# A change to a kernel

A Trainium2 kernel in raw Bass. Each change is traced through the code before it is run; then its result is given, and at the end why.

## The inputs

From the reference program:

~~~python
kernel_name = 'mk_decoder_postln_d1_seqx_r8_5a9664'
~~~

The reference program's inputs, by name, type and shape:

~~~text
x: float32 [64, 64, 128]
ctx_1024: float32 [64, 64, 128]
L0_attn_mask: bool [4, 256]
L0_attn_W_qk: float32 [128, 1024]
L0_attn_W_v: float32 [128, 128]
L0_attn_W_out: float32 [128, 128]
L0_attn_b_out: float32 [128]
L0_attn_conv: float32 [8, 21]
L0_xattn_w_igate: float32 [4, 384]
L0_xattn_b_igate: float32 [4]
L0_xattn_w_fgate: float32 [4, 384]
L0_xattn_b_fgate: float32 [4]
L0_xattn_ln_weight: float32 [128]
L0_ffn_shared_up: float32 [1, 128, 512]
L0_ffn_shared_down: float32 [1, 512, 128]
L0_ffn_routed_up: float32 [8, 128, 512]
L0_ffn_routed_down: float32 [8, 512, 128]
L0_ffn_router_w: float32 [128, 8]
~~~

## The kernel

This version passes the check below. Parts that the changes do not touch are left out, as marked.

~~~python
import concourse.bass as bass
from concourse import mybir
from contextlib import ExitStack
F32 = mybir.dt.float32
F32R = mybir.dt.float32r
BF16 = mybir.dt.bfloat16
I32 = mybir.dt.int32
ALU = mybir.AluOpType
ACT = mybir.ActivationFunctionType
AX = mybir.AxisListType
P = 128
B, S, D = 64, 64, 128
NT = B * S // P
GT = 4
NG = NT // GT
W = GT * P
H, DQ = 8, 64
# ... lines 18 to 20 left out
FF, E = 512, 8
# ... lines 22 to 28 left out
RT = 2 * GT
# ... lines 30 to 34 left out
        self.eng, self.sem, self.base, self.n = eng, sem, 0, 0
# ... lines 36 to 39 left out
    def start(self, base):
        self.base, self.n = base, 0
# ... lines 42 to 44 left out
def spread(ap, shape):
    return ap.unsqueeze(len(shape) - 1).broadcast_to(shape)
def decoder_layer(nc, x, ctx_in, w_qk, w_v, w_out, b_out, conv, w_ig, b_ig, w_fg, b_fg, ln_w,
                  sh_up, sh_down, ro_up, ro_down, router_w, out):
    es = ExitStack()
    def sb(name, shape, dt=F32):
# ... lines 51 to 57 stand in the diff
    conv_pad = nc.dram_tensor("conv_pad", (H, P), F32, kind="Internal").ap()
    slots = nc.dram_tensor("slots", (E * REG + SLOT_TILES * P, ROW), F32, kind="Internal").ap()
    routed = nc.dram_tensor("routed", (2 * B * S + DUMP * P, D), F32, kind="Internal").ap()
    tkr = sb("tkr", [P, NT, ROW])
    tok = tkr[:, :, 0:D]
    x2T = sb("x2T", [P, NT * P])
    wup = sb("wup", [P, E * FF])
    wdn = sb("wdn", [P, E * FC * D])
    sup = sb("sup", [P, FF])
    sdn = sb("sdn", [P, FC, D])
    ident = sb("ident", [P, P])
# ... lines 69 to 71 left out
    causal = sb("causal", [P, NH * S], BF16)
    eps = sb("eps", [P, 1])
# ... lines 74 to 81 stand in the diff
    cin = sb("cin", [H, 2 * MAXPOS + 1])
    bias = sb("bias", [P, H, S])
    gw = sb("gw", [2 * NH, 3 * D])
# ... lines 85 to 89 left out
    lnw = sb("lnw", [P, D])
    rw = sb("rw", [P, E])
# ... lines 92 to 102 stand in the diff
    rden = sb("rden", [P, GT, H])
    o = sb("o", [P, D])
    oT = sb("oT", [P, P])
    res = sb("res", [P, GT, D])
    stats = sb("stats", [P, GT, 6])
    mv = sb("mv", [P, GT, 2])
    lnv = sb("lnv", [P, GT])
# ... lines 110 to 116 stand in the diff
    vals = [sb(f"vals{n}", [P, GT, NH, DH + 1]) for n in range(2)]
    fpre = sb("fpre", [P, P])
# ... lines 119 to 125 left out
    keep_s = sb("keep_s", [P, 2, S])
    drop_s = sb("drop_s", [P, 2, S])
# ... lines 128 to 181 left out
    shT = [qblk[a][:, :, :, :].rearrange("p n h s -> p (n h s)").rearrange("p (c w) -> p c w", w=W) for a in range(2)]
    NX = 8
    xr = [zbuf[:, n * ROW:(n + 1) * ROW] for n in range(NX)]
    yr = [zbuf[:, NX * ROW + n * D:NX * ROW + (n + 1) * D] for n in range(4)]
    xrT = cT[0][:, 0:2 * P].rearrange("p (a d) -> p a d", a=2)
    wst = prob[:, 0:2, :]
# ... lines 188 to 195 stand in the diff
    rstd1_ok x2_ok bsteps x2T_ps lg_ps lg_ok lmax_ok lexp_ok tokb_ok lnd_ok fl_ps hlw_ok
    tk_ok x2e_ok shift_ok rsteps hotb_ok rank_ps rk_ok slot_ok cnt_ok toff_ok st_pad iota_ok
# ... lines 198 to 204 left out
    def g4(t):
        return bass.ds(t, GT)
# ... lines 207 to 217 left out
    block = es.enter_context(nc.Block())
    @block.sync
    def _(sp):
        def load_x(g):
            r = slice(g * GT, g * GT + GT)
            if g > 0:
# ... lines 224 to 231 stand in the diff
                         (bf[:, :], bass.AP(tensor=b_fg.tensor, offset=0, ap=[[0, P // NH], [1, NH], [1, 1]])),
                         (rw[:, :], router_w),
                         (lnw[:, :], bass.AP(tensor=ln_w.tensor, offset=0, ap=[[0, P], [1, D]]))):
# ... lines 235 to 238 left out
        sp.dma_start(hankel, bass.AP(tensor=conv_pad.tensor, offset=0, ap=[[1, S], [P, H], [1, S]])).then_inc(s["ld_hank"], 16)
        for g in range(1, NG):
            load_x(g)
        sp.wait_ge(s["pre_ok"], 1)
        for n in range(SLOT_TILES // DUMP):
            rows = slice(E * REG + n * DUMP * P, E * REG + (n + 1) * DUMP * P)
# ... lines 245 to 251 stand in the diff
            if g > 0:
                sp.wait_ge(s["cT_ps"], g)
            sp.dma_start(cs[:, :, :], ctx_tok[:, g * GT:g * GT + GT, :]).then_inc(s["cs_ok"], 16)
        def second_copy(g):
            r = slice(g * GT, g * GT + GT)
            sp.wait_ge(s["x2_ok"], GT * g + GT)
            if g > 0:
                sp.wait_ge(s["tk_ok"], 16 * g)
            sp.dma_start(tk1[:, r, 0:D], tok[:, r, :]).then_inc(s["tk_ok"], 16)
# ... lines 261 to 266 stand in the diff
                context(g + 5)
        sp.wait_ge(s["cnt_ok"], 1)
# ... lines 269 to 286 left out
        for g in range(NG):
# ... lines 288 to 290 left out
            for k, y in enumerate((y0, y1)):
                sp.dma_start(y[:, r, :], routed[k * B * S:(k + 1) * B * S, :].rearrange("(p t) d -> p t d", t=NT)[:, r, :])\
                    .then_inc(ld_y[g], 16)
        for g in range(NG):
            r = slice(g * GT, g * GT + GT)
# ... lines 296 to 299 left out
    @block.gpsimd
    def _(pool):
# ... lines 302 to 311 stand in the diff
        st(pool.tensor_copy(identb[:, :], ident[:, :]))
        st(pool.memset(flip[:, :], 0.0))
        st(pool.affine_select(out=flip[:, :].rearrange("p (a s) -> p a s", a=2), in_=flip[:, :].rearrange("p (a s) -> p a s", a=2),
                              compare_op=ALU.not_equal, fill=1.0, base=1 - S, pattern=[[0, 2], [1, S]], channel_multiplier=1))
        st(pool.memset(causal[:, :], 0.0))
        for a in range(2):
            v = causal[a * S:(a + 1) * S, :].rearrange("p (h s) -> p h s", h=NH)
            st(pool.affine_select(out=v, in_=v, compare_op=ALU.is_ge, fill=-BIG, base=0,
                                  pattern=[[0, NH], [1, S]], channel_multiplier=-1))
# ... lines 321 to 328 stand in the diff
            st(pool.affine_select(out=v, in_=v, compare_op=ALU.is_ge, fill=0.0, base=-h * DH, pattern=[[0, DH]], channel_multiplier=1))
            st(pool.affine_select(out=v, in_=v, compare_op=ALU.is_ge, fill=0.0, base=(h + 1) * DH - 1, pattern=[[0, DH]], channel_multiplier=-1))
        st(pool.tensor_tensor(cen[:, :], cen[:, :], ident[:, :], ALU.add))
        st(pool.iota(io_e[:, :], [[-1, E]], base=E, channel_multiplier=0, allow_small_or_imprecise_dtypes=True))
        st(pool.iota(io_128[:, :], [[P, NT]], base=0, channel_multiplier=0, allow_small_or_imprecise_dtypes=True))
        st(pool.iota(io_reg[:, :], [[REG, E]], base=0, channel_multiplier=0, allow_small_or_imprecise_dtypes=True))
# ... lines 335 to 358 stand in the diff
                pool.wait_ge(s["res1_ok"], g)
            pool.tensor_tensor(hlw[:, :, :].rearrange("p (k h) d -> p k (h d)", k=GT),
                               hst[g % 2][:, :, :].rearrange("p (k h) d -> p k (h d)", k=GT),
                               lnw[:, :].unsqueeze(1).broadcast_to([P, GT, D]), ALU.mult).then_inc(s["hlw_ok"], 1)
# ... lines 363 to 369 left out
        pool.wait_ge(s["s_ps"], NT)
        pool.iota(tk1[:, :, :].bitcast(I32)[:, :, DEST], [[1, NT]], base=B * S, channel_multiplier=NT).then_inc(s["iota_ok"], 1)
# ... lines 372 to 378 left out
        with pool.Fori(0, SLOT_TILES // NX) as i:
            for n in range(NX):
                pause(pool, s["y_ok"], NX * i + n + 1, s["passed_pool"])
                pool.indirect_dma_start(routed, bass.IndirectOffsetOnAxis(ap=xr[n][:, :].bitcast(I32)[:, DEST:DEST + 1], axis=0),
# ... lines 383 to 400 stand in the diff
        def pT_evac(g, k):
            act.wait_ge(s["pT_ps"], GT * g + k + 1)
# ... lines 403 to 409 stand in the diff
            act.wait_ge(ln_sem, count)
            act.activation(r_out, ln_out, ACT.Exp, scale=-0.5).then_inc(r_sem, 1)
        def v_evac(g, first):
            act.wait_ge(s["v_ps"], g + 1)
            if not first:
                act.wait_ge(s["av_ps"], GT * g)
            for half in range(2):
                r = slice(half * S, half * S + S)
                act.activation(vblk[r, :, half, 0:DV], bank[7][r, :].rearrange("p (n d) -> p n d", d=DV),
                               ACT.Copy).then_inc(s["v_ok"], 1)
        def turned_x(g):
            act.wait_ge(s["x1T_ps"], g + 1)
            act.activation(xTp[g % 2][:, :], x_bank(g)[:, :], ACT.Copy).then_inc(s["x1T_ok"], 1)
        def turned_ctx(g):
            act.wait_ge(s["cT_ps"], g + 1)
            act.activation(cT[g % 2][:, :], c_bank(g)[:, :], ACT.Copy).then_inc(s["cT_ok"], 1)
        def queries(g, h):
            r = slice(h * DH, (h + 1) * DH)
            act.activation(qblk[g % 2][r, :, h, :], x_bank(g)[r, :].rearrange("p (n s) -> p n s", s=S),
                           ACT.Copy).then_inc(s["qblk_ok"], 1)
        def values(g):
            act.wait_ge(s["vc_ps"], g + 1)
            act.activation(vals[g % 2][:, :, :, 0:DH], c_bank(g)[:, :].rearrange("p (k h d) -> p k h d", k=GT, h=NH),
                           ACT.Copy).then_inc(s["vals_ok"], 1)
        def gates(g):
            act.wait_ge(s["g_ps"], g + 1)
            act.activation(flog[:, :], bank[7][:, 0:P], ACT.Abs, bias=bf[:, 0:1]).then_inc(s["fabs_ok"], 1)
            act.activation(fpre[:, :], bank[7][:, 0:P], ACT.Identity, bias=bf[:, 0:1])
            act.wait_ge(s["fabs_ok"], g + 1)
            act.activation(flog[:, :], flog[:, :], ACT.Exp, scale=-1.0).then_inc(s["fexp_ok"], 1)
            act.wait_ge(s["fexp_ok"], g + 1)
            act.activation(flog[:, :], flog[:, :], ACT.Ln, bias=1.0).then_inc(s["flog_ok"], 1)
        def maxima(g):
            act.wait_ge(s["mrow_ok"], g + 1)
            act.activation(emx[:, :], mrow[:, :], ACT.Exp, scale=-1.0).then_inc(s["emx_ok"], 1)
# ... lines 445 to 521 stand in the diff
            act.wait_ge(s["x2T_ps"], g + 1)
            act.activation(x2T[:, g * W:(g + 1) * W], bank[2][:, :], ACT.Copy).then_inc(s["x2e_ok"], 1)
# ... lines 524 to 526 left out
        def floors(g):
            act.wait_ge(s["fl_ps"], g + 1)
            act.activation(floor[g % 2][:, :, :], bank[7][:, 2 * P:3 * P].rearrange("p (k r) -> p k r", k=GT)[:, :, 0:NH],
                           ACT.Copy).then_inc(s["floor_ok"], 1)
# ... lines 531 to 535 left out
        def heads_keep(g):
# ... lines 537 to 539 left out
            for j in range(2):
                act.activation(hst[g % 2][:, 8 * j:8 * j + 8, :], heads_of(j), ACT.Copy).then_inc(s["h_ok"], 1)
        def squares(g):
            for j in range(2):
                act.activation(hsq[:, 8 * j:8 * j + 8, :], heads_of(j), ACT.Square).then_inc(s["hsq_ok"], 1)
            act.activation(nsq[:, :], nrm[:, :, :].rearrange("p k h -> p (k h)"), ACT.Square, scale=LN_EPS ** 0.5,
                           bias=neps[:, 0:1]).then_inc(s["nsq_ok"], 1)
        def rsqrt_h(g):
# ... lines 548 to 550 left out
            act.activation(hrs[:, :], hln[:, :], ACT.Exp, scale=-0.5).then_inc(s["hrs_ok"], 1)
        def rsqrt_x(g):
            rsqrt(s["mv1_ok"], GT * g + GT, mv[:, :, 1], lnv[:, :], s["lnv1_ok"], rstd[:, :], s["rstd1_ok"], g + 1)
        def group_b(g):
            now, before, last = 0 <= g < NG, 0 <= g - 1 < NG, 0 <= g - 2 < NG
# ... lines 556 to 621 left out
        def last_rstd(g):
            r = slice(g * GT, g * GT + GT)
            act.wait_ge(s["mv2_ok"], GT * g + GT)
            act.activation(lnf[:, r], mvf[:, r, 1], ACT.Ln, bias=eps[:, 0:1]).then_inc(s["lnv2_ok"], 1)
            act.wait_ge(s["lnv2_ok"], g + 1)
            act.activation(rstdf[:, r], lnf[:, r], ACT.Exp, scale=-0.5).then_inc(s["rstd2_ok"], 1)
        def last_act(g):
            act.wait_ge(s["shift_ok"], min(g + 1, NG - 1))
            for t in range(g * GT, g * GT + A_TILES[g][0]):
                m = act.activation(fin[:, t, :], total(t), ACT.Identity, scale=rstdf[:, t:t + 1], bias=shift[:, t:t + 1])
# ... lines 632 to 637 left out
        last_act(NG - 1)
# ... lines 639 to 702 stand in the diff
        def prob_turn(g, k):
            pe.wait_ge(s["exp_ok"], GT * g + k + 1)
            pe.wait_ge(s["pT_ok"], GT * g + k + 1)
            for j in range(4):
                m = pe.transpose(bank[6][:, j * P:(j + 1) * P], prob[:, k, j * P:(j + 1) * P], ident[:, :])
# ... lines 708 to 776 stand in the diff
            pe.wait_ge(s["cs_ok"], 16 * (g + 1))
            for k in range(GT):
                m = pe.transpose(c_bank(g)[:, k * P:(k + 1) * P], cs[:, k, :], ident[:, :])
            m.then_inc(s["cT_ps"], 1)
        def turn_x(g):
            if g > 0:
                pe.wait_ge(s["qblk_ok"], NH * g)
            pe.wait_ge(s["x1_ok"], GT * g + GT)
            for k in range(GT):
                m = pe.transpose(x_bank(g)[:, k * P:(k + 1) * P], tok[:, g * GT + k, :], ident[:, :])
            m.then_inc(s["x1T_ps"], 1)
        def centred(g):
            for k in range(GT):
                m = mm(c_bank(g)[:, k * P:(k + 1) * P], cT[g % 2][:, k * P:(k + 1) * P], cen[:, :], start=True, stop=True)
            m.then_inc(s["vc_ps"], 1)
        def gates(g):
# ... lines 793 to 796 left out
            for ty in range(2):
                for n, src in enumerate((xTp[g % 2], cT[g % 2])):
                    for k in range(GT):
# ... lines 800 to 815 stand in the diff
        def qk(g, k):
# ... lines 817 to 861 left out
        def ranks(r):
# ... lines 863 to 866 left out
            mm(bank[2][:, RT * E:2 * RT * E], onesb[:, :], hb, start=True, stop=True).then_inc(s["rank_ps"], 1)
        def group_b(g):
            now, last = 0 <= g < NG, 0 <= g - 2 < NG
# ... lines 870 to 891 left out
            if last:
                router(g - 2)
            if second:
# ... lines 895 to 901 stand in the diff
        def sh_up_mm(g):
            for c in range(FC):
                if g >= 1:
                    pe.wait_ge(s["sh_ok"], FC * (g - 1) + c + 1)
                mm(bank[SH_BANK[c]][:, :], sup[:, c * P:(c + 1) * P], x2T[:, g * W:(g + 1) * W],
# ... lines 907 to 937 left out
        def turn(t, n, i):
# ... lines 939 to 941 left out
            pe.transpose(bank[n % 2][:, 0:P], xr[n % NX][:, 0:D], ident[:, :]).then_inc(s["xr_ps"], 1)
# ... lines 943 to 977 left out
        def sums(g):
# ... lines 979 to 981 left out
            mm(bank[FIN_BANK[g]][:, :], ident[:, :], y1[:, r, :], start=False, stop=True, skip_group_check=True).then_inc(s["tot_ps"], 1)
# ... lines 983 to 987 left out
        pe.wait_ge(s["ld_wup"], 16)
# ... lines 989 to 1001 left out
    def _(dve):
        tt, tsc, stt = dve.tensor_tensor, dve.tensor_scalar, dve.scalar_tensor_tensor
        dve.sem_inc(s["res_ok"], GT)
        dve.sem_inc(s["pT_ok"], 1)
        st = Steps(dve, s["vsteps"])
        dve.wait_ge(s["ld_conv"], 16)
        lo = S - 1 - MAXPOS
        nn = 2 * MAXPOS + 1
        dve.tensor_copy(cpad[:, lo:lo + nn], cin[:, :]).then_inc(s["cpad_ok"], 1)
        dve.tensor_copy(cpad[:, 0:lo], cin[:, 0:1].broadcast_to([H, lo])).then_inc(s["cpad_ok"], 1)
        dve.tensor_copy(cpad[:, lo + nn:P], cin[:, nn - 1:nn].broadcast_to([H, P - lo - nn])).then_inc(s["cpad_ok"], 1)
        st(dve.memset(eps[:, :], LN_EPS))
        st(dve.memset(onesb[:, :], 1.0))
        st(dve.memset(one8[:, :], 1.0))
# ... lines 1016 to 1025 stand in the diff
        st(dve.memset(keep_s[:, :, 0], 0.0))
        st(dve.memset(drop_s[:, :, :], 0.0))
        st(dve.memset(drop_s[:, :, 0], -BIG))
        st(dve.memset(neps[:, :], LN_EPS ** 0.5 * 1e-6))
        st(dve.memset(segm[:, :, :], 1.0))
# ... lines 1031 to 1037 stand in the diff
        dve.wait_ge(s["gwT_ps"], 1)
        st(dve.tensor_copy(gwT[:, :, :], bank[6][:, 0:24].rearrange("p (a b) -> p a b", a=3)))
        st(tt(gwT[:, 1, :], gwT[:, 1, :], gwT[:, 2, :], ALU.add))
        for n in range(2):
            for ty, cols in ((0, NH), (1, 0)):
                st(dve.tensor_copy(wg[n][:, ty, :].rearrange("p (j h) -> p j h", h=NH),
                                   gwT[:, n, cols:cols + NH].unsqueeze(1).broadcast_to([P, HR // NH, NH])))
        dve.wait_ge(s["const_p"], 3)
        st(dve.tensor_reduce(row[:, :], ident[:, :].rearrange("p (k r) -> p r k", k=GT)[:, 0:2 * NH, :], AX.X, ALU.add))
        st(dve.tensor_reduce(a_mul[:, :], row[:, 0:NH], AX.X, ALU.add))
        st(dve.tensor_reduce(a_add[:, :], row[:, NH:2 * NH], AX.X, ALU.add))
        st(tsc(a_add[:, :], a_add[:, :], -1.0, None, ALU.mult))
        dve.sem_inc(s["gw_ok"], 1)
        def layernorm(g, mv_sem, rstd_sem, src, dst, done):
            dve.wait_ge(rstd_sem, g + 1)
            for k in range(GT):
                tsc(dst[:, k, :], src[:, k, :], mv[:, k, 0:1], rstd[:, k:k + 1],
                    ALU.subtract, ALU.mult).then_inc(done, 1)
# ... lines 1056 to 1067 stand in the diff
        def residual(g, k):
# ... lines 1069 to 1081 stand in the diff
        ist = Steps(dve, s["igsteps"])
        I_STEPS = 4
        def front(g):
            ist.start(g * I_STEPS)
            dve.wait_ge(s["flog_ok"], g + 1)
            ist(stt(logf[:, :], fpre[:, :], 0.0, flog[:, :], ALU.min, ALU.subtract))
            ist(dve.tensor_tensor_scan(cumf[:, :], keep_s[:, :, :].rearrange("p a s -> p (a s)"), logf[:, :], 0.0,
                                       ALU.mult, ALU.add))
            ist(stt(arow[:, :], bank[7][:, P:2 * P], bi[:, 0:1], cumf[:, :], ALU.add, ALU.subtract))
            if g > 0:
                dve.wait_ge(s["rh_ok"], NH * g)
            ist(dve.tensor_tensor_scan(amax[:, :], drop_s[:, :, :].rearrange("p a s -> p (a s)"), arow[:, :], -BIG,
                                       ALU.add, ALU.max))
# ... lines 1095 to 1125 stand in the diff
        def score(g, k):
# ... lines 1127 to 1130 left out
            stt(cmat[:, k % 2, :], bank[3 + k % 2][:, 0:256], DH ** -0.5, decay[:, k % 2, :],
                ALU.mult, ALU.mult).then_inc(s["c_ok"], 1)
        def normaliser(g):
# ... lines 1134 to 1141 left out
            stt(nrm[:, :, :], floor[g % 2][:, :, :], 1e11, nrm[:, :, :], ALU.min, ALU.max).then_inc(s["nrm_ok"], 1)
# ... lines 1143 to 1147 left out
        def variance(g):
# ... lines 1149 to 1151 left out
            stt(hva[:, :], hva[:, :], 1.0 / DH, nsq[:, :], ALU.mult, ALU.add).then_inc(s["hva_ok"], 1)
        def residual_b(g):
            dve.wait_ge(s["hrs_ok"], g + 1)
            dve.wait_ge(s["hlw_ok"], g + 1)
            tt(hlw[:, :, :], hlw[:, :, :], spread(hrs[:, :], [P, GT * NH, DH]), ALU.mult).then_inc(s["hn_ok"], 1)
            dve.wait_ge(s["hn_ok"], g + 1)
            h3 = hlw[:, :, :].rearrange("p (k h) d -> p k (h d)", k=GT)
            tt(res[:, :, :], h3, tok[:, g4(g * GT), :], ALU.add).then_inc(s["res1_ok"], 1)
# ... lines 1160 to 1172 left out
        def route_logits(b):
            dve.wait_ge(s["lg_ok"], 2 * b + 2)
            r(dve.tensor_reduce(m8[:, :], lg[:, :, :], AX.X, ALU.max))
            tt(lg[:, :, :], lg[:, :, :], spread(m8[:, :], full), ALU.subtract).then_inc(s["lmax_ok"], 1)
        def route_choice(b):
# ... lines 1178 to 1191 left out
            tt(hotb[:, :, :], hot[:, 0, :, :], hot[:, 1, :, :], ALU.add).then_inc(s["hotb_ok"], 1)
# ... lines 1193 to 1208 left out
        def slot_table():
            dve.wait_ge(s["slot_ok"], NR)
            last = cume[0:1, :, RT]
            dve.tensor_copy(padi[:, :], last).then_inc(s["cnt_ok"], 1)
# ... lines 1213 to 1226 left out
        def base(g):
# ... lines 1228 to 1231 left out
            stt(tg, tg, 2.0, bank[4 + g % 2][:, :].rearrange("p (k d) -> p k d", k=GT),
                ALU.mult, ALU.add).then_inc(s["base_ok"], 1)
        def group_b(g):
            now, before, last, after = 0 <= g < NG, 0 <= g - 1 < NG, 0 <= g - 2 < NG, 0 <= g + 1 < NG
# ... lines 1236 to 1269 left out
        dve.wait_ge(s["const_p"], N_TABLES)
# ... lines 1271 to 1292 left out
        def w_out(t, n):
# ... lines 1294 to 1296 left out
            dve.tensor_copy(wst[:, n % 2, :], wup[:, bass.ds(e * FF, FF)]).then_inc(s["wst_ok"], 1)
        def y_out(t, n, times):
# ... lines 1299 to 1301 left out
            tsc(yr[n % 4][:, :], bank[6 + n % 2][:, 0:D], xr[n % NX][:, GATE:GATE + 1], None,
                ALU.mult).then_inc(s["y_ok"], 1)
# ... lines 1304 to 1310 left out
        dve.wait_ge(s["ld_wup"], 16)
# ... lines 1312 to 1334 left out
        def shifts(g):
            r = slice(g * GT, g * GT + GT)
            dve.wait_ge(s["rstd2_ok"], g + 1)
            stt(shift[:, r], mvf[:, r, 0], -1.0, rstdf[:, r], ALU.mult, ALU.mult).then_inc(s["shift_ok"], 1)
# ... lines 1339 to 1375 left out
~~~

## The check

Each version is built for the chip and then run in the instruction-level simulator with its race detector on. The run must end, and the outputs must be finite and agree with the reference within bounds. A version can fail by a data race, a semaphore race, a deadlock, NaN or inf, wrong values, a read of memory that it has not written, or a refusal by the build. The simulator fills memory that was never written with NaN and refuses most reads of bytes that still belong to an earlier tile. The race detector takes semaphore waits and drains, with what follows from them, as order. Queue order serves between TensorE's matmuls and transposes, except in the row-tile case below; on another engine it does not order a compute instruction's write after an earlier compute instruction's read, whatever the distance. It also counts as data races, when nothing orders them, two engines on one PSUM bank and 32-partition quadrant, reads included; two matmuls from different row tiles of one tiling mode into one bank and quadrant; and two Pool instructions in which different Q7 cores both read or both write the same 16 partitions, the cores being counted from each operand's start partition. A wait on an engine's compute instruction covers its earlier compute instructions. Most reads of SBUF or PSUM bytes last written under another tensor's name are refused, padding included.

## Change 1, to the kernel above

~~~diff
--- before.py
+++ after.py
@@ -51,7 +51,9 @@
         return es.enter_context(nc.sbuf_tensor(name, shape, dt))
     def sem(name):
         return es.enter_context(nc.semaphore(name))
-    bank = [es.enter_context(nc.psum_tensor(f"bank{n}", [P, 512], F32)) for n in range(8)]
+    pair = es.enter_context(nc.psum_tensor("pair", [P, 2, 512], F32))
+    bank = [pair[:, n, :] for n in range(2)]
+    bank += [es.enter_context(nc.psum_tensor(f"bank{n}", [P, 512], F32)) for n in range(2, 8)]
     x_tok = x.rearrange("(t a) s d -> (a s) t d", a=2)
     ctx_tok = ctx_in.rearrange("(t a) s d -> (a s) t d", a=2)
     out_tok = out.rearrange("(t a) s d -> (a s) t d", a=2)
@@ -74,8 +76,8 @@
     bout = sb("bout", [P, D])
     wv = sb("wv", [P, D])
     wo = sb("wo", [P, D])
-    pairw_hi = sb("pairw_hi", [P, H, D], F32R)
-    pairw_lo = sb("pairw_lo", [P, H, D], F32R)
+    wq_hi = sb("wq_hi", [P, H, D], F32R)
+    wq_lo = sb("wq_lo", [P, H, D], F32R)
     xT_hi = sb("xT_hi", [P, W], F32R)
     xT_lo = sb("xT_lo", [P, W], F32R)
     cpad = sb("cpad", [H, P])
@@ -92,11 +94,12 @@
     flip = sb("flip", [S, P])
     xT = sb("xT", [P, W])
     zbuf = sb("zbuf", [P, max(H * W, NT * ROW)])
-    z = zbuf[:, 0:H * W].rearrange("p (h w) -> p h w", h=H)
+    z = [a[:, 0:H * W].rearrange("p (h w) -> p h w", h=H) for a in (zbuf, wup)]
     tk1 = zbuf[:, 0:NT * ROW].rearrange("p (t r) -> p t r", r=ROW)
     prob = sb("prob", [P, GT, H * S])
     wqk = prob[:, 0:2, :].rearrange("p a b -> p (a b)")
-    wqkT = prob[:, 2:4, :].rearrange("p a (b c) -> p (a b) c", c=P)
+    wqk_cut = wqk.rearrange("p (w e c d) -> p w c e d", w=2, e=2, c=H // 2)
+    wq_cut = [w[:, :, :].rearrange("p (w c) (e d) -> p w c e d", w=2, e=2) for w in (wq_hi, wq_lo)]
     negmax = sb("negmax", [P, GT, H])
     probT = sb("probT", [P, GT * P])
     vblk = sb("vblk", [P, GT * 8, 2, DV + 1])
@@ -110,7 +113,7 @@
     rstd = sb("rstd", [P, GT])
     cs = sb("cs", [P, GT, D])
     x1T = sb("x1T", [P, W])
-    hankel = x1T[0:S, :].rearrange("p (h s) -> p h s", h=H)
+    hankel = probT[0:S, :].rearrange("p (h s) -> p h s", h=H)
     xTp = [xT, x1T]
     cT = [sb(f"cT{n}", [P, W]) for n in range(2)]
     qblk = [sb(f"qblk{n}", [P, 2 * GT, NH, S]) for n in range(2)]
@@ -188,8 +191,8 @@
     hT = prob[:, 2:4, :]
     y0, y1, fin = (a[:, :].rearrange("p (t d) -> p t d", d=D) for a in (wup, wdn, x2T))
     names = """ld_tok ld_wqk ld_conv ld_hank hank_ps bias_ok qzero_ok ld_attn ld_small ld_gw ld_wup ld_wdn ld_sh st_cpad cpad_ok
-    const_p const_v wqkT_ps wqkT_ok pw_ps pw_ok gwT_ps gw_ok vsteps xT_ps xT_ok xhi_ok xlo_ok
-    pwlo_ok z_ps z_ok s_ps v_ps v_ok logit_ok exp_ok pT_ps pT_ok av_ps o_ok oT_ps oT_ok pr_ps
+    const_p const_v wq_ok read_ok gwT_ps gw_ok vsteps xT_ps xT_ok xhi_ok xlo_ok
+    wqlo_ok z_ps z_ok s_ps v_ps v_ok logit_ok exp_ok pT_ps pT_ok av_ps o_ok oT_ps oT_ok pr_ps
     res_ok stat_ok mv_ok lnv_ok rstd_ok x1_ok asteps cs_ok x1T_ps x1T_ok cT_ps cT_ok g_ps
     vc_ps nrm_ok nsq_ok fabs_ok fexp_ok flog_ok igsteps al_ok rh_ok mrow_ok emx_ok floor_ok qblk_ok
     vals_ok dd_ps decay_ok c_ok u_ps h_ok hsq_ok hva_ok hn_ok hln_ok hrs_ok res1_ok mv1_ok lnv1_ok
@@ -224,8 +227,8 @@
                 sp.wait_ge(s["ld_tok"], 16 * g)
             sp.dma_start(tok[:, r, :], x_tok[:, r, :]).then_inc(s["ld_tok"], 16)
         sp.dma_start(cin[:, :], conv).then_inc(s["ld_conv"], 16)
+        load_x(0)
         sp.dma_start(wqk, w_qk).then_inc(s["ld_wqk"], 16)
-        load_x(0)
         sp.dma_start(gw[0:NH, :], w_ig).then_inc(s["ld_gw"], 16)
         sp.dma_start(gw[NH:2 * NH, :], w_fg).then_inc(s["ld_gw"], 16)
         for dst, src in ((bi[:, :], bass.AP(tensor=b_ig.tensor, offset=0, ap=[[0, P // NH], [1, NH], [1, 1]])),
@@ -245,7 +248,6 @@
             sp.dma_start(slots[rows, :].rearrange("(b p) r -> p b r", p=P), prefill[:, :, :]).then_inc(s["st_out"], 16)
         sp.dma_start(sup[:, :], sh_up[0]).then_inc(s["ld_sh"], 16)
         sp.dma_start(sdn[:, :, :], sh_down[0].rearrange("(c p) h -> p c h", p=P)).then_inc(s["ld_sh"], 16)
-        sp.dma_start(wup[:, :].rearrange("p (e f) -> p e f", e=E), ro_up.rearrange("e h f -> h e f")).then_inc(s["ld_wup"], 16)
         sp.dma_start(wdn[:, :].rearrange("p (e c h) -> p e c h", e=E, c=FC),
                      ro_down.rearrange("e (c p) h -> p e c h", p=P)).then_inc(s["ld_wdn"], 16)
         def context(g):
@@ -261,6 +263,7 @@
         for g in range(5):
             context(g)
         sp.wait_ge(s["iota_ok"], 1)
+        sp.dma_start(wup[:, :].rearrange("p (e f) -> p e f", e=E), ro_up.rearrange("e h f -> h e f")).then_inc(s["ld_wup"], 16)
         for g in range(NG):
             second_copy(g)
             if g + 5 < NG:
@@ -302,10 +305,15 @@
         st = Steps(pool, s["const_p"])
         def x_lo(g, q):
             pool.wait_ge(s["xhi_ok"], g + 1)
-            if not (isinstance(g, int) and g == 0):
-                pool.wait_ge(s["z_ps"], H * g)
+            pool.wait_ge(s["z_ps"], H * g)
             pool.wait_ge(s["xT_ok"], g + 1)
             pool.tensor_tensor(xT_lo[:, :], xTp[q][:, :], xT_hi[:, :], ALU.subtract).then_inc(s["xlo_ok"], 1)
+        def bias_in(g):
+            r = g4(g * GT) if not isinstance(g, int) else slice(g * GT, g * GT + GT)
+            pool.wait_ge(s["ld_attn"], 16 * 3)
+            pool.wait_ge(s["xT_ps"], g + 1)
+            pool.tensor_tensor(tok[:, r, :], tok[:, r, :], bout[:, :].unsqueeze(1).broadcast_to([P, GT, D]), ALU.add)\
+                .then_inc(s["tokb_ok"], 1)
         st(pool.memset(ident[:, :], 0.0))
         st(pool.affine_select(out=ident[:, :], in_=ident[:, :], compare_op=ALU.not_equal, fill=1.0,
                               base=0, pattern=[[-1, P]], channel_multiplier=1))
@@ -321,8 +329,6 @@
         st(pool.memset(trib[:, :], 1.0))
         st(pool.affine_select(out=trib[:, :], in_=trib[:, :], compare_op=ALU.is_gt, fill=0.0, base=0,
                               pattern=[[1, P]], channel_multiplier=-1))
-        x_lo(0, 0)
-        pool.wait_ge(s["xlo_ok"], 1)
         st(pool.memset(cen[:, :], -1.0 / DH))
         for h in range(NH):
             v = cen[:, h * DH:(h + 1) * DH]
@@ -335,24 +341,18 @@
         st(pool.iota(io_tau[:, :], [[1, SLOT_TILES]], base=0, channel_multiplier=0, allow_small_or_imprecise_dtypes=True))
         st(pool.iota(ext[:, :, 0], [[REG, E]], base=0, channel_multiplier=0, allow_small_or_imprecise_dtypes=True))
         st(pool.iota(tkr[:, :, :].bitcast(I32)[:, :, DEST], [[1, NT]], base=0, channel_multiplier=NT))
+        bias_in(0)
+        x_lo(1, 1)
+        bias_in(1)
         st(pool.memset(prefill[:, :, :], 0.0))
         pool.iota(prefill[:, :, :].bitcast(I32)[:, :, DEST], [[P, DUMP]], base=2 * B * S,
                   channel_multiplier=1).then_inc(s["pre_ok"], 1)
-        def bias_in(g):
-            r = g4(g * GT) if not isinstance(g, int) else slice(g * GT, g * GT + GT)
-            pool.wait_ge(s["xT_ps"], g + 1)
-            pool.tensor_tensor(tok[:, r, :], tok[:, r, :], bout[:, :].unsqueeze(1).broadcast_to([P, GT, D]), ALU.add)\
-                .then_inc(s["tokb_ok"], 1)
-        pool.wait_ge(s["ld_attn"], 16 * 3)
-        bias_in(0)
-        x_lo(1, 1)
-        bias_in(1)
         for q in range(2):
             pool.memset(qblk[q][:, :, :, :], 0.0).then_inc(s["qzero_ok"], 1)
         with pool.Fori(1, NG // 2) as i:
             for n in range(2):
+                bias_in(2 * i + n)
                 x_lo(2 * i + n, n)
-                bias_in(2 * i + n)
         def weighted(g):
             pool.wait_ge(s["h_ok"], 2 * g + 2)
             if g > 0:
@@ -383,18 +383,16 @@
                                         yr[n % 4][:, :], None).then_inc(sc_y[n % 4], 16)
     @block.scalar
     def _(act):
-        def x_hi(g):
+        def x_hi(g, q):
+            act.wait_ge(s["xT_ok"], g + 1)
+            act.wait_ge(s["z_ps"], H * g)
+            act.activation(xT_hi[:, :], xTp[q][:, :], ACT.Copy).then_inc(s["xhi_ok"], 1)
+        def x_evac(g, q):
             act.wait_ge(s["xT_ps"], g + 1)
-            if not (isinstance(g, int) and g == 0):
-                act.wait_ge(s["z_ps"], H * g)
-            act.activation(xT_hi[:, :], bank[7][:, :], ACT.Copy).then_inc(s["xhi_ok"], 1)
-        def x_evac(g, q):
             act.activation(xTp[q][:, :], bank[7][:, :], ACT.Copy).then_inc(s["xT_ok"], 1)
-        def z_evac(g, h):
+        def z_evac(g, h, q):
             act.wait_ge(s["z_ps"], H * g + h + 1)
-            if h == 0 and not (isinstance(g, int) and g == 0):
-                act.wait_ge(s["s_ps"], GT * g)
-            act.activation(z[:, h, :], bank[4 + h % 2][:, :], ACT.Copy).then_inc(s["z_ok"], 1)
+            act.activation(z[q][:, h, :], bank[4 + h % 2][:, :], ACT.Copy).then_inc(s["z_ok"], 1)
         def exps(g, k):
             act.wait_ge(s["logit_ok"], GT * g + k + 1)
             act.activation(prob[:, k, :], prob[:, k, :], ACT.Exp).then_inc(s["exp_ok"], 1)
@@ -403,7 +401,7 @@
             act.activation(probT[:, :], bank[6][:, :], ACT.Copy).then_inc(s["pT_ok"], 1)
         def oT_evac(g, k):
             act.wait_ge(s["oT_ps"], GT * g + k + 1)
-            act.activation(oT[:, :], bank[k][:, 136:136 + P], ACT.Copy).then_inc(s["oT_ok"], 1)
+            act.activation(oT[:, :], bank[2 + k % 2][:, 136:136 + P], ACT.Copy).then_inc(s["oT_ok"], 1)
         def rsqrt(mv_sem, need, src, ln_out, ln_sem, r_out, r_sem, count):
             act.wait_ge(mv_sem, need)
             act.activation(ln_out, src, ACT.Ln, bias=eps[:, 0:1]).then_inc(ln_sem, 1)
@@ -445,77 +443,83 @@
             for h in range(NH):
                 act.activation(rh[g % 2][:, :, h, :], amax[:, :].rearrange("p (a s) -> p a s", a=2), ACT.Identity,
                                scale=row[:, NH + h:NH + h + 1], bias=row[:, h:h + 1]).then_inc(s["rh_ok"], 1)
-        def group_a(g, q, more, first=False, front=False):
-            v_evac(g, first)
+        def group_a(g, q, more, turn=True, first=False, front=False):
+            if more:
+                x_hi(g + 1, 1 - q)
             if not first:
-                oT_evac(g - 1, GT - 1)
-            if more:
-                x_hi(g + 1)
-                x_evac(g + 1, 1 - q)
-            exps(g, 0)
-            if not first:
-                rsqrt_a(g - 1)
-            pT_evac(g, 0)
+                pT_evac(g - 1, 3)
+                oT_evac(g - 1, 2)
             if front:
                 turned_ctx(0)
                 turned_x(0)
+            exps(g, 0)
             if more:
-                z_evac(g + 1, 0)
+                z_evac(g + 1, 0, 1 - q)
+                z_evac(g + 1, 1, 1 - q)
+            v_evac(g, first)
+            pT_evac(g, 0)
+            if not first:
+                oT_evac(g - 1, 3)
             exps(g, 1)
-            if more:
-                z_evac(g + 1, 1)
-            pT_evac(g, 1)
-            if more:
-                z_evac(g + 1, 2)
-            oT_evac(g, 0)
             if front:
                 gates(0)
-            exps(g, 2)
             if more:
-                z_evac(g + 1, 3)
-            pT_evac(g, 2)
-            if more:
-                z_evac(g + 1, 4)
-            oT_evac(g, 1)
+                z_evac(g + 1, 2, 1 - q)
+                z_evac(g + 1, 3, 1 - q)
+            if not first:
+                rsqrt_a(g - 1)
+            pT_evac(g, 1)
+            oT_evac(g, 0)
             if front:
                 act.wait_ge(s["qzero_ok"], 2)
                 for h in range(NH):
                     queries(0, h)
+            exps(g, 2)
+            if more:
+                z_evac(g + 1, 4, 1 - q)
+                z_evac(g + 1, 5, 1 - q)
+            if turn:
+                x_evac(g + 2, q)
+            if front:
                 values(0)
+            pT_evac(g, 2)
+            oT_evac(g, 1)
             exps(g, 3)
             if more:
-                z_evac(g + 1, 5)
-            pT_evac(g, 3)
-            if more:
-                z_evac(g + 1, 6)
-            oT_evac(g, 2)
-            if more:
-                z_evac(g + 1, 7)
+                z_evac(g + 1, 6, 1 - q)
+                z_evac(g + 1, 7, 1 - q)
         def rsqrt_a(g):
             rsqrt(s["mv_ok"], GT * g + GT, mv[:, :, 1], lnv[:, :], s["lnv_ok"], rstd[:, :], s["rstd_ok"], g + 1)
         act.preload_act_table_set("natural_log_exp_and_others")
         act.dma_start(wv[:, :], w_v).then_inc(s["ld_attn"], 16)
         act.dma_start(wo[:, :], w_out).then_inc(s["ld_attn"], 16)
         act.dma_start(bout[:, :], bass.AP(tensor=b_out.tensor, offset=0, ap=[[0, P], [1, D]])).then_inc(s["ld_attn"], 16)
-        act.wait_ge(s["wqkT_ps"], 1)
-        act.activation(wqkT[:, 0:4, :], bank[0][:, :].rearrange("p (a b) -> p a b", a=4), ACT.Copy).then_inc(s["wqkT_ok"], 1)
-        act.activation(wqkT[:, 4:8, :], bank[1][:, :].rearrange("p (a b) -> p a b", a=4), ACT.Copy).then_inc(s["wqkT_ok"], 1)
-        x_hi(0)
+        act.wait_ge(s["xT_ps"], 1)
+        act.activation(xT_hi[:, :], bank[7][:, :], ACT.Copy).then_inc(s["xhi_ok"], 1)
+        act.wait_ge(s["ld_wqk"], 16)
+        for w in range(2):
+            for e in range(2):
+                act.activation(wq_cut[0][:, w, :, e, :], wqk_cut[:, w, :, e, :], ACT.Copy,
+                               scale=DQ ** -0.5 if w == 0 else 1.0).then_inc(s["wq_ok"], 1)
+        act.wait_ge(s["xlo_ok"], 1)
         x_evac(0, 0)
-        act.wait_ge(s["pw_ps"], 1)
-        for a in range(2):
-            act.activation(pairw_hi[:, a:H:2, :], bank[2 + a][:, :].rearrange("p (a b) -> p a b", a=4),
-                           ACT.Copy, scale=DQ ** -0.5).then_inc(s["pw_ok"], 1)
-        for h in range(H):
-            z_evac(0, h)
+        for h in range(2):
+            z_evac(0, h, 0)
+        x_evac(1, 1)
+        for h in range(2, H):
+            z_evac(0, h, 0)
         act.wait_ge(s["const_v"], 1)
-        group_a(0, 0, True, True)
-        with act.Fori(0, (NG - 2) // 2) as i:
+        group_a(0, 0, True, first=True)
+        with act.Fori(0, (NG - 4) // 2) as i:
             for n in range(2):
                 group_a(2 * i + 1 + n, 1 - n, True)
-        group_a(NG - 1, 1, False, front=True)
-        oT_evac(NG - 1, GT - 1)
+        group_a(NG - 3, 1, True)
+        group_a(NG - 2, 0, True, turn=False)
+        group_a(NG - 1, 1, False, turn=False, front=True)
+        pT_evac(NG - 1, 3)
+        oT_evac(NG - 1, 2)
         maxima(0)
+        oT_evac(NG - 1, 3)
         rsqrt_a(NG - 1)
         turned_ctx(1)
         def x2_keep(g):
@@ -639,64 +643,69 @@
     @block.tensor
     def _(pe):
         mm = pe.matmul
-        pe.wait_ge(s["const_p"], 3)
-        pe.wait_ge(s["ld_wqk"], 16)
-        for c in range(H):
-            m = pe.transpose(bank[c // 4][:, (c % 4) * P:(c % 4 + 1) * P], wqk[:, c * P:(c + 1) * P], ident[:, :])
-        m.then_inc(s["wqkT_ps"], 1)
+        def warm(n):
+            for _ in range(n):
+                mm(bank[6][:, 0:P], ident[:, :], ident[:, :], start=True, stop=True)
+        def x_turn(g):
+            pe.wait_ge(s["ld_tok"], 16 * (g + 1))
+            if g == 1:
+                pe.wait_ge(s["xT_ok"], 1)
+            if g >= 2:
+                pe.wait_ge(s["v_ok"], 2 * (g - 1))
+            for k in range(GT):
+                m = pe.transpose(bank[7][:, k * P:(k + 1) * P], tok[:, g * GT + k, :], ident[:, :])
+            m.then_inc(s["xT_ps"], 1)
+        def z_mm(g, h):
+            if h == 0:
+                pe.wait_ge(s["xlo_ok"], g + 1)
+            if g > 0 or h >= 2:
+                pe.wait_ge(s["z_ok"], H * g + h - 1)
+            mm(bank[4 + h % 2][:, :], wq_hi[:, h, :], xT_hi[:, :], start=True, stop=False)
+            mm(bank[4 + h % 2][:, :], wq_lo[:, h, :], xT_hi[:, :], start=False, stop=False)
+            mm(bank[4 + h % 2][:, :], wq_hi[:, h, :], xT_lo[:, :], start=False, stop=True).then_inc(s["z_ps"], 1)
+        pe.wait_ge(s["const_p"], 2)
+        warm(6)
+        x_turn(0)
+        warm(5)
+        for h in range(H):
+            if h % 4 == 0:
+                pe.wait_ge(s["wqlo_ok"], 2 + h // 2)
+            z_mm(0, h)
+            if h == 3:
+                x_turn(1)
+            if h == 5:
+                pe.wait_ge(s["ld_hank"], 16)
+                mm(bank[2][:, :], flip[:, :], hankel.rearrange("p h s -> p (h s)"), start=True, stop=True).then_inc(s["hank_ps"], 1)
         pe.wait_ge(s["ld_gw"], 32)
         for c in range(3):
             m = pe.transpose(bank[6][:, 8 * c:8 * c + 8], gw[:, c * D:(c + 1) * D], ident[0:8, 0:8])
         m.then_inc(s["gwT_ps"], 1)
-        def x_turn(g):
-            pe.wait_ge(s["ld_tok"], 16 * (g + 1))
-            if not (isinstance(g, int) and g == 0):
-                pe.wait_ge(s["v_ok"], 2 * g)
-            for k in range(GT):
-                m = pe.transpose(bank[7][:, k * P:(k + 1) * P], tok[:, g * GT + k, :], ident[:, :])
-            m.then_inc(s["xT_ps"], 1)
-        x_turn(0)
-        pe.wait_ge(s["wqkT_ok"], 2)
-        for a in range(2):
-            for j in range(4):
-                r = slice(a * DQ, (a + 1) * DQ)
-                m = mm(bank[2 + a][:, j * P:(j + 1) * P], wqkT[r, 4 + j, :], wqkT[r, j, :], start=True, stop=True)
-        m.then_inc(s["pw_ps"], 1)
-        pe.wait_ge(s["pwlo_ok"], 2)
-        pe.wait_ge(s["xlo_ok"], 1)
-        def z_mm(g, h, early=False):
-            if h == 0 and not (isinstance(g, int) and g == 0):
-                pe.wait_ge(s["xlo_ok"], g + 1)
-            if not (early and h < 2):
-                pe.wait_ge(s["z_ok"], H * g + h - 1)
-            mm(bank[4 + h % 2][:, :], pairw_hi[:, h, :], xT_hi[:, :], start=True, stop=False)
-            mm(bank[4 + h % 2][:, :], pairw_lo[:, h, :], xT_hi[:, :], start=False, stop=False)
-            mm(bank[4 + h % 2][:, :], pairw_hi[:, h, :], xT_lo[:, :], start=False, stop=True).then_inc(s["z_ps"], 1)
-        for h in range(H):
-            z_mm(0, h, True)
-            if h == 5:
-                pe.wait_ge(s["ld_hank"], 16)
-                mm(bank[1][:, :], flip[:, :], hankel.rearrange("p h s -> p (h s)"), start=True, stop=True).then_inc(s["hank_ps"], 1)
-        pe.wait_ge(s["ld_attn"], 16 * 3)
-        pe.wait_ge(s["const_v"], 1)
         def proj(g, k):
             pe.wait_ge(s["oT_ok"], GT * g + k + 1)
-            mm(bank[k][:, 264:264 + D], oT[:, :], wo[:, :], start=True, stop=True).then_inc(s["pr_ps"], 1)
+            mm(bank[2 + k % 2][:, 264:264 + D], oT[:, :], wo[:, :], start=True, stop=True).then_inc(s["pr_ps"], 1)
         def out_turn(g, k):
             pe.wait_ge(s["o_ok"], GT * g + k + 1)
-            pe.transpose(bank[k][:, 136:136 + P], o[:, :], ident[:, :]).then_inc(s["oT_ps"], 1)
-        def scores(g, q, k):
-            pe.wait_ge(s["res_ok"], GT * g + k + 1)
-            for a in range(2):
-                c = slice(k * P + a * S, k * P + a * S + S)
-                m = mm(bank[k][a * S:(a + 1) * S, :], xTp[q][:, c], z[:, :, c], start=True, stop=True)
+            pe.transpose(bank[2 + k % 2][:, 136:136 + P], o[:, :], ident[:, :]).then_inc(s["oT_ps"], 1)
+        def scores(g, k):
+            if k == 0:
+                pe.wait_ge(s["z_ok"], H * g + H)
+            if g > 0 or k > 0:
+                pe.wait_ge(s["read_ok"], GT * g + k)
+            zg = z[g % 2]
+            for c in range(H // 2):
+                for e in range(2):
+                    for a in range(2):
+                        r, t = slice(e * DQ, (e + 1) * DQ), slice(k * P + a * S, k * P + a * S + S)
+                        m = mm(bank[e][a * S:(a + 1) * S, c * S:(c + 1) * S], zg[r, c, t], zg[r, H // 2 + c, t],
+                               start=True, stop=True)
             m.then_inc(s["s_ps"], 1)
-        def values(g, q):
+        def values(g):
+            pe.wait_ge(s["xT_ok"], min(g + 2, NG))
             for k in range(GT):
                 for a in range(2):
                     for half in range(2):
                         m = mm(bank[7][half * S:(half + 1) * S, k * P + a * 64:k * P + a * 64 + 64],
-                               xTp[q][:, k * P + a * S:k * P + a * S + S],
+                               xTp[g % 2][:, k * P + a * S:k * P + a * S + S],
                                wv[:, :].rearrange("p (j e d) -> p e j d", e=2, d=DV)[:, half],
                                start=True, stop=True)
             m.then_inc(s["v_ps"], 1)
@@ -708,69 +717,66 @@
             m.then_inc(s["pT_ps"], 1)
         def heads(g, k):
             pe.wait_ge(s["pT_ok"], GT * g + k + 2)
+            pe.wait_ge(s["res_ok"], GT * g + k + 3)
             if k == 0:
                 pe.wait_ge(s["v_ok"], 2 * g + 2)
             for j in range(4):
                 for a in range(2):
-                    m = mm(bank[k][a * S:(a + 1) * S, j * 34:j * 34 + 34],
+                    m = mm(bank[2 + k % 2][a * S:(a + 1) * S, j * 34:j * 34 + 34],
                            probT[:, j * P + a * S:j * P + a * S + S],
                            vblk[:, k * 8 + a * 4 + j, :, :], start=True, stop=True)
             m.then_inc(s["av_ps"], 1)
-        def group_a(g, q, more, first=False):
-            pe.wait_ge(s["z_ok"], H * g + H)
-            if g == 0:
-                pe.wait_ge(s["bias_ok"], 1)
-            scores(g, q, 0)
+        def group_a(g):
+            more, first, last = g + 1 < NG, g == 0, g == NG - 1
+            scores(g, 0)
             if not first:
-                out_turn(g - 1, GT - 1)
-            if more:
-                x_turn(g + 1)
-            scores(g, q, 1)
-            if not first:
-                proj(g - 1, GT - 1)
-            scores(g, q, 2)
-            scores(g, q, 3)
-            if g == NG - 1:
+                prob_turn(g - 1, 3)
+                out_turn(g - 1, 2)
+            values(g)
+            if last:
                 pe.wait_ge(s["const_p"], N_CONST)
                 pe.wait_ge(s["gw_ok"], 1)
                 turn_ctx(0)
                 turn_x(0)
-            prob_turn(g, 0)
             if more:
                 z_mm(g + 1, 0)
-            heads(g, 0)
-            if more:
                 z_mm(g + 1, 1)
-            prob_turn(g, 1)
+            if not first:
+                heads(g - 1, 3)
+                proj(g - 1, 2)
+            scores(g, 1)
+            prob_turn(g, 0)
+            if not first:
+                out_turn(g - 1, 3)
             if more:
                 z_mm(g + 1, 2)
-            if g == NG - 1:
+                z_mm(g + 1, 3)
+            if last:
+                pe.wait_ge(s["v_ok"], 2 * NG)
                 gates(0)
+            heads(g, 0)
+            if not first:
+                proj(g - 1, 3)
+            scores(g, 2)
+            prob_turn(g, 1)
             out_turn(g, 0)
-            heads(g, 1)
-            if more:
-                z_mm(g + 1, 3)
-            if g == NG - 1:
-                centred(0)
-            proj(g, 0)
-            prob_turn(g, 2)
             if more:
                 z_mm(g + 1, 4)
+                z_mm(g + 1, 5)
+            if g + 2 < NG:
+                x_turn(g + 2)
+            if last:
+                centred(0)
+            heads(g, 1)
+            proj(g, 0)
+            scores(g, 3)
+            prob_turn(g, 2)
             out_turn(g, 1)
-            heads(g, 2)
-            if more:
-                z_mm(g + 1, 5)
-            proj(g, 1)
-            prob_turn(g, 3)
             if more:
                 z_mm(g + 1, 6)
-            out_turn(g, 2)
-            heads(g, 3)
-            if more:
                 z_mm(g + 1, 7)
-            proj(g, 2)
-            if more:
-                values(g + 1, 1 - q)
+            heads(g, 2)
+            proj(g, 1)
         def turn_ctx(g):
             if g > 0:
                 pe.wait_ge(s["vals_ok"], g)
@@ -800,16 +806,20 @@
                         m = mm(bank[7][k * HR:(k + 1) * HR, ty * P:(ty + 1) * P], wg[n][:, ty, :], src[:, k * P:(k + 1) * P],
                                start=(n == 0), stop=(n == 1), skip_group_check=True)
             m.then_inc(s["g_ps"], 1)
-        pe.wait_ge(s["xT_ok"], 1)
-        values(0, 0)
-        group_a(0, 0, True, True)
-        for g in range(1, NG - 1):
-            group_a(g, g % 2, True)
-        group_a(NG - 1, 1, False)
-        out_turn(NG - 1, GT - 1)
-        pe.wait_ge(s["res_ok"], GT + NT - 2)
+        pe.wait_ge(s["ld_attn"], 16 * 3)
+        pe.wait_ge(s["const_v"], 1)
+        pe.wait_ge(s["bias_ok"], 1)
+        for g in range(NG):
+            group_a(g)
+        prob_turn(NG - 1, 3)
+        out_turn(NG - 1, 2)
+        pe.wait_ge(s["read_ok"], NT)
         turn_ctx(1)
-        proj(NG - 1, GT - 1)
+        heads(NG - 1, 3)
+        proj(NG - 1, 2)
+        out_turn(NG - 1, 3)
+        turn_x(1)
+        proj(NG - 1, 3)
         def floors(g):
             pause(pe, s["emx_ok"], g + 1, s["passed_pe"])
             pe.transpose(bank[7][:, 2 * P:3 * P], emx[:, :], ident[:, :]).then_inc(s["fl_ps"], 1)
@@ -895,7 +905,6 @@
                 turn_x(g + 2)
             if now:
                 av(g, 3)
-        turn_x(1)
         pe.wait_ge(s["res_ok"], NT + GT)
         for g in range(NG):
             group_b(g)
@@ -1016,10 +1025,13 @@
         st(dve.memset(vblk[:, :, :, :], 0.0))
         st(dve.memset(vblk[0:S, :, 0, DV:DV + 1], 1.0))
         st(dve.memset(vblk[S:P, :, 1, DV:DV + 1], 1.0))
-        for a in range(2):
-            dve.wait_ge(s["pw_ok"], a + 1)
-            stt(pairw_lo[:, a:H:2, :], bank[2 + a][:, :].rearrange("p (a b) -> p a b", a=4), DQ ** -0.5,
-                pairw_hi[:, a:H:2, :], ALU.mult, ALU.subtract).then_inc(s["pwlo_ok"], 1)
+        dve.wait_ge(s["xhi_ok"], 1)
+        tt(xT_lo[:, :], bank[7][:, :], xT_hi[:, :], ALU.subtract).then_inc(s["xlo_ok"], 1)
+        for w in range(2):
+            for e in range(2):
+                dve.wait_ge(s["wq_ok"], 2 * w + e + 1)
+                stt(wq_cut[1][:, w, :, e, :], wqk_cut[:, w, :, e, :], DQ ** -0.5 if w == 0 else 1.0, wq_cut[0][:, w, :, e, :],
+                    ALU.mult, ALU.subtract).then_inc(s["wqlo_ok"], 1)
         for q in range(2):
             st(dve.memset(vals[q][:, :, :, DH:DH + 1], 1.0))
         st(dve.memset(keep_s[:, :, :], 1.0))
@@ -1031,7 +1043,7 @@
         st(dve.memset(segm[:, :, 0], 0.0))
         dve.sem_inc(s["const_v"], 1)
         dve.wait_ge(s["hank_ps"], 1)
-        dve.tensor_copy(bias[:, :, :].rearrange("p h s -> p (h s)"), bank[1][:, :]).then_inc(s["bias_ok"], 1)
+        dve.tensor_copy(bias[:, :, :].rearrange("p h s -> p (h s)"), bank[2][:, :]).then_inc(s["bias_ok"], 1)
         dve.wait_ge(s["bias_ok"], 1)
         dve.wait_ge(s["ld_small"], 16 * 4)
         st(tsc(lnw[:, :], lnw[:, :], 1.0, None, ALU.add))
@@ -1056,12 +1068,14 @@
         def scores(g, k, st):
             dve.wait_ge(s["s_ps"], GT * g + k + 1)
             p3 = prob[:, k, :].rearrange("p (h j) -> p h j", h=H)
-            st(tt(prob[:, k, :], bank[k][:, :], bias[:, :, :].rearrange("p h j -> p (h j)"), ALU.add))
+            tt(prob[:, k, :].rearrange("p (e x) -> p e x", e=2), pair[:, :, 0:256],
+               bias[:, :, :].rearrange("p (e c) j -> p e (c j)", e=2), ALU.add).then_inc(s["read_ok"], 1)
+            dve.wait_ge(s["read_ok"], GT * g + k + 1)
             st(dve.tensor_reduce(negmax[:, k, :], p3, AX.X, ALU.max))
             tt(p3, p3, spread(negmax[:, k, :], [P, H, S]), ALU.subtract).then_inc(s["logit_ok"], 1)
         def head_out(g, k, st):
             dve.wait_ge(s["av_ps"], GT * g + k + 1)
-            u = bank[k][:, 0:136].rearrange("p (h d) -> p h d", h=H)
+            u = bank[2 + k % 2][:, 0:136].rearrange("p (h d) -> p h d", h=H)
             st(dve.reciprocal(rden[:, k, :], u[:, :, DV]))
             tt(o[:, :].rearrange("p (h d) -> p h d", h=H), u[:, :, 0:DV],
                spread(rden[:, k, :], [P, H, DV]), ALU.mult).then_inc(s["o_ok"], 1)
@@ -1069,13 +1083,13 @@
             dve.wait_ge(s["pr_ps"], GT * g + k + 1)
             if k == 0:
                 dve.wait_ge(s["tokb_ok"], g + 1)
-            tt(res[:, k, :], bank[k][:, 264:264 + D], tok[:, g * GT + k, :], ALU.add).then_inc(s["res_ok"], 1)
+            tt(res[:, k, :], bank[2 + k % 2][:, 264:264 + D], tok[:, g * GT + k, :], ALU.add).then_inc(s["res_ok"], 1)
             dve.wait_ge(s["res_ok"], GT * g + k + 1 + GT)
             dve.bn_stats(stats[:, k, :], res[:, k, :]).then_inc(s["stat_ok"], 1)
             pause(dve, s["stat_ok"], GT * g + k + 1, s["passed_dve"])
             dve.bn_aggr(mv[:, k, :], stats[:, k, :]).then_inc(s["mv_ok"], 1)
         ast = Steps(dve, s["asteps"])
-        A_STEPS = 3 * GT
+        A_STEPS = 2 * GT
         def x1_out(g):
             layernorm(g, s["mv_ok"], s["rstd_ok"], res, tok[:, g4(g * GT), :], s["x1_ok"])
             dve.wait_ge(s["x1_ok"], GT * g + GT)
@@ -1095,31 +1109,37 @@
             tt(mrow[:, :], cumf[:, :], amax[:, :], ALU.add).then_inc(s["mrow_ok"], 1)
             tsc(al[g % 2][:, :], arow[:, :], a_mul[:, 0:1], a_add[:, 0:1], ALU.mult, ALU.add).then_inc(s["al_ok"], 1)
             assert ist.n == I_STEPS
-        def group_a(g, first, more=True, last=False):
-            ast.start(g * A_STEPS)
+        def group_a(g, first=False, last=False):
+            ast.start(0 if first else g * A_STEPS - 2)
+            if not first:
+                head_out(g - 1, 2, ast)
             scores(g, 0, ast)
             if not first:
-                residual(g - 1, GT - 1)
+                residual(g - 1, 2)
+                head_out(g - 1, 3, ast)
             scores(g, 1, ast)
+            if not first:
+                residual(g - 1, 3)
+            head_out(g, 0, ast)
             scores(g, 2, ast)
-            head_out(g, 0, ast)
             if not first:
                 x1_out(g - 1)
+            residual(g, 0)
             head_out(g, 1, ast)
             scores(g, 3, ast)
-            residual(g, 0)
-            head_out(g, 2, ast)
-            residual(g, 1)
             if last:
                 front(0)
-            head_out(g, 3, ast)
-            residual(g, 2)
-            assert ast.n == A_STEPS
-        group_a(0, True)
+            residual(g, 1)
+            assert ast.n == A_STEPS - (2 if first else 0)
+        group_a(0, first=True)
         with dve.Fori(1, NG - 1) as g:
-            group_a(g, False)
-        group_a(NG - 1, False, False, True)
-        residual(NG - 1, GT - 1)
+            group_a(g)
+        group_a(NG - 1, last=True)
+        ast.start(NG * A_STEPS - 2)
+        head_out(NG - 1, 2, ast)
+        residual(NG - 1, 2)
+        head_out(NG - 1, 3, ast)
+        residual(NG - 1, 3)
         x1_out(NG - 1)
         dve.wait_ge(s["const_p"], N_CONST)
         bst = Steps(dve, s["bsteps"])
~~~

### Trace

1. Hunks in order.
- PSUM: `pair` [P,2,512] supplies bank 0 and 1; banks 2 to 7 are unchanged.
- `pairw_*` becomes `wq_*`, same size. `z` becomes two buffers, in zbuf and wup. `wqkT` goes; `wqk_cut` and `wq_cut` appear. `hankel` moves from x1T to probT.
- Semaphores: `wqkT_*` and `pw_*` go; `wq_ok`, `read_ok` and `wqlo_ok` come.
- SP: load_x(0) moves ahead of wqk; the wup load moves behind `iota_ok`.
- Pool: `x_lo(0, 0)` and its wait go; bias_in moves up.
- ACT: x_hi reads xTp; new start and group_a order.
- PE: warm matmuls, early x_turn, `const_p` wait 3 -> 2, new score matmuls, av/oT/proj in bank 2+k%2.
- DVE: makes the first xT_lo and wq_lo; one-step score read; A_STEPS 2*GT; new order.

2. Head layout. wqk columns are (w e c d), so head e*4+c. `wq_cut` puts w*4+c in the head axis and e*64+d in columns. z[:, c, :] then holds q of heads c (partitions 0-63) and 4+c (64-127); z[:, 4+c, :] holds k. Scores put head e*4+c at bank e, columns c*64, and DVE maps (e x) to prob. The old form scaled by DQ**-0.5 once; the new one scales only w == 0. The values agree.

3. Row tiles. Score operands start at partition 0 or 64. e=0 writes only bank 0, e=1 only bank 1, so no bank takes two row tiles. The DVE add has one PSUM input, `pair[:, :, 0:256]`; the Trainium skill allows one and says a read may span banks. `scores` waits `read_ok` >= 4g+k, so DVE has left both banks first.

4. z buffers. E*FF = 4096 = H*W, so wup fits. z_evac(2,0) writes z[0] after `z_ps` >= 17; that matmul follows scores(0,3) on PE, and the wait covers it. The wup load follows `iota_ok`, which follows `s_ps` >= NT = 32. Closed.

5. Bank 7. Group 0: ACT reads it (xhi_ok 1), DVE reads it (xlo_ok 1), ACT waits `xlo_ok` 1 and evacuates, and x_turn(1) waits `xT_ok` 1. Later, values(g) waits xT_ok g+2 and x_turn(g+2) waits v_ok 2(g+1). The three engines stay serial.

6. Bank 2+k%2. heads(g,k) waits res_ok 4g+k+3. With the initial 4, tile 0 needs 3, tile 1 needs 4, and tile 2 needs 5, which is residual(0,0). Inside a tile, o_ok, oT_ok and pr_ps chain DVE, PE, ACT, PE, DVE. Tiles of equal parity never overlap.

7. Step counts: scores give 4 and head_out 4, so 8 = A_STEPS. The first group has 6, group 1 starts at 6, and the tail starts at 62. ACT groups are 0, then 1-4 in the Fori, then 5, 6, 7; x_evac(g+2) runs for g = 0..5, as on PE.

8. Deadlock, middle trip. DVE residual(g-1,2) needs proj(g-1,2), which stands behind values(g) (xT_ok g+2, set in group g-1), z(g+1,0) (xlo from Pool after x_hi at ACT's group start) and heads(g-1,3) (pT_evac(g-1,3), second in ACT's group). residual(g-1,3) needs heads(g,0), which needs pT_evac(g,0), after v_evac, whose av_ps 4g is met by heads(g-1,3). The start also flows: z_mm(0,3) needs z_ok 2, which ACT gives before `x_evac(1, 1)`. In the tail, SP's context(1) needs cT_ps 1 and pre_ok, and pre_ok needs only x_lo(1,1). No cycle appears.

9. xlo_ok is now raised by DVE once, then by Pool. Pool's first increment waits z_ps 8, after PE's wait for 1, and xhi_ok 2, after ACT's. No different increments can meet one wait.

10. Removed Pool block. `x_lo(0, 0)` stood after Pool's ident, identb, flip, causal and trib steps. PE's wait `xlo_ok` >= 1 therefore also told PE that those earlier Pool instructions were done. Now `xlo_ok` 1 comes from `tt(xT_lo[:, :], bank[7][:, :], xT_hi[:, :], ALU.subtract)` on DVE. Which Pool products does PE read before another Pool wait? ident and flip.

11. ident: memset is const_p 1, affine_select is 2, and PE waits `const_p` 2. Covered.

12. flip: identb's tensor_copy is step 3, `st(pool.memset(flip[:, :], 0.0))` is 4, and its affine_select is 5. At h == 5 PE issues `mm(bank[2][:, :], flip[:, :], hankel...)`. PE's waits before it are const_p 2, ld_tok 16 and 32, xlo_ok 1, wqlo_ok 2 and 4, z_ok up to 4, xT_ok 1 and ld_hank 16. None is const_p 5.

13. Does one of them carry flip indirectly? wqlo_ok and xlo_ok come from DVE, whose earlier printed waits are ld_conv, xhi_ok and wq_ok; its `const_p` 3 wait stands after hank_ps. z_ok, xT_ok, wq_ok and xhi_ok come from ACT, which waits xT_ps, ld_wqk, xlo_ok and z_ps, with no Pool semaphore; `const_v` comes later and is DVE's. ld_tok and ld_wqk are SP loads. ld_hank follows the cpad round trip; lines 235 to 238 are left out, so an extra wait there cannot be seen, but the transfer needs only conv_pad, fed from cin by DVE. SP's printed `pre_ok` wait is after it.

14. So Pool's writes of flip and PE's read of it share no order. On a usual schedule Pool finishes long before h == 5, since wqk must load first, so the bytes are probably right; the missing order is itself the fault to a detector that counts only waits and drains. The other lost covers: identb, causal and trib are read later, behind `const_p` N_CONST waits on PE.

15. hankel in probT: the first pT_evac waits pT_ps 1, a later PE instruction than the hank matmul. Bank 2 is reused by heads(0,0) after `bias_ok`. These close.

16. Weighing: layout, banks, counts and progress hold. The one open place is flip, read at h == 5 under a const_p wait of only 2 while flip needs 5, after the Pool-made xlo_ok was replaced by DVE's. That is unordered on every schedule, with likely correct values, so a data race report is forecast. A read of unwritten flip is the less likely face of the same fault, and an unseen wait in the hankel store lines is the residual chance of a pass.

Verdict before the run: it fails with a data race (chance of passing: 10 in 100).

### Result

The version failed with a data race.

~~~text
RaceCondition: Single-core race (core 0)
READ(flip) without proper synchronization with prior op WRITE(flip) which is Pool instruction #10, but this READ is only synchronized with Pool instructions through #7.
Prior Instruction I-608 :  PL TensorScalarAffineSelect out=[dt.float32@flip_set:[[128, 64], [1, 128]]] in=[R[Pool_val_1065353216_609], dt.float32@flip_set:[[128, 64], [1, 128]]] base=-63 pattern=[[0, 2], [1, 64]] channel_multiplier=1 compare_op=AluOpType.not_equal fill_value=nan  update:S[const_p]++1
Current Instruction I-2032 :  PE Matmult wait:S[ld_hank]>=16 out=[dt.float32@bank2_set:[[512, 128], [1, 512]]] in=[dt.float32@probT_set:[[512, 64], [1, 512]], dt.float32@flip_set:[[128, 64], [1, 128]]] start_tensor_calc=True stop_tensor_calc=True tile_size=(64, 128) tile_position=(0, 0)  update:S[hank_ps]++1
~~~

## Trying a fix

Steps 10 to 14 found this fault. Prior Pool #10 is flip's affine_select (`base=-63`), const_p step 5; the PE read waiting `ld_hank` is synchronized only through #7, const_p step 2. A repair must order PE after step 5; a `const_p` wait beside the hank matmul delays no earlier matmul.

~~~diff
--- before.py
+++ after.py
@@ -675,4 +675,5 @@
                 x_turn(1)
             if h == 5:
+                pe.wait_ge(s["const_p"], 5)
                 pe.wait_ge(s["ld_hank"], 16)
                 mm(bank[2][:, :], flip[:, :], hankel.rearrange("p h s -> p (h s)"), start=True, stop=True).then_inc(s["hank_ps"], 1)
~~~

The count of five is reached by flip's second write, and a wait on it covers the memset as well. Pool reaches step 5 without needing PE, so no cycle arises. Later Pool products read by PE stand behind the `N_CONST` wait. Printed chains for prob, probT, o, oT and the banks close; the remaining risk is a second fault hidden by this early report, perhaps in the left-out bank choices of the last group. Chance of passing: 82 in 100.

The patched version passed the check.

The pass confirms the missing order: no race on `flip` is left, and no second fault showed. The patch cures it, waiting for exactly the fifth step; the patched version was not run on a chip. It gives up no part of the change. Raising PE's first `const_p` wait from 2 to 5 would also order the read, though that was not run, but would hold the warm matmuls and `x_turn(0)` behind `flip`. The forecast's fear about left-out bank choices was a guess, and nothing came of it. Its sentence that later Pool products stand behind the `N_CONST` wait is too broad: Pool's `xT_lo` is read from group 1 on behind `xlo_ok`, before that wait.

## Why change 1 failed

The rule is that only waits and drains, with what follows from them, order two engines; it comes from the check's text. The Trainium skill's architecture page says engines run in parallel and unsynced access to one memory is a real hazard, so a chip gives no guarantee either. Before the change, PE's wait on Pool's own `xlo_ok` covered `flip`.

The trace in hindsight. Steps 10 to 12 decided it. Recounted and right: 17, 32, 62, waits of `z_ok` up to 4, `wqlo_ok` 2 and 4, A_STEPS 8.

Step 8 is false where it says "pre_ok needs only x_lo(1,1)": `bias_in(0)` and `bias_in(1)` also stand before it, with `ld_attn` 48 and `xT_ps` 1 and 2. No cycle follows.

Step 13 rested in part on left-out lines 235 to 238; the message shows that `ld_hank` brings no order after `flip`'s select. Step 14's other covers rest partly on unseen readers; the patched version passes. Its "probably right" bytes are a guess.

To carry over. When a change moves the producer of a semaphore to another engine, or takes a wait on it away, list what the old producer's engine had finished before its increment, and check that each reader that relied on that wait is still ordered after those instructions, by a wait with a sufficient count, a drain, or what follows from them.
